# A change to a kernel

A Trainium2 kernel in raw Bass. Each change is traced through the code before it is run; then its result is given, and at the end why.

## The inputs

From the reference program:

~~~python
kernel_name = 'mk_flamingo_gated_d2_seqx_r8_3fe86b'
~~~

The reference program's inputs, by name, type and shape:

~~~text
x: float32 [16, 128, 256]
ctx_2048: float32 [16, 128, 256]
itok_BxS_0_1023: int32 [16, 128]
g_xattn: float32 [2]
g_ffn: float32 [2]
L0_xattn_ssm_kernel: float32 [16, 256]
L0_xattn_D: float32 [16]
L0_ffn_Wr: float32 [16, 256]
L0_ffn_bias: float32 [16]
L0_ffn_Wg: float32 [16, 256, 128]
L0_ffn_Wu: float32 [16, 256, 128]
L0_ffn_Wd: float32 [16, 128, 256]
L0_ffn_sWg: float32 [256, 128]
L0_ffn_sWu: float32 [256, 128]
L0_ffn_sWd: float32 [128, 256]
L1_xattn_W_kvc: float32 [256, 64]
L1_xattn_W_dq: float32 [256, 96]
L1_xattn_W_uq: float32 [96, 2048]
L1_xattn_W_qr: float32 [96, 1024]
L1_xattn_W_uk: float32 [64, 2048]
L1_xattn_W_kr: float32 [64, 64]
L1_xattn_W_uv: float32 [64, 2048]
L1_xattn_W_o: float32 [2048, 256]
L1_ffn_w1: float32 [682, 256]
L1_ffn_w3: float32 [682, 256]
L1_ffn_w2: float32 [256, 682]
~~~

## The kernel

This version passes the check below. Parts that the changes do not touch are left out, as marked.

~~~python
import concourse.bass as bass
from concourse import mybir
from contextlib import ExitStack
B, S, D = 16, 128, 256
NT = 16
DK = D // 128
E, I = 16, 128
NH0, HD0 = 16, 8
NB = 47
H, HD, KVC, QC, R = 16, 128, 64, 96, 64
HID = 682
NC = (HID + 127) // 128
LAST = HID - (NC - 1) * 128
NPAIR = HD0 * (HD0 + 1) // 2
PA = 21
PB = NPAIR - PA
LN_EPS = 1e-5
W_EPS = 1e-9
NEG = -1e30
LOOKBACK = 8
FFN_ROWS = (26, 27)
FFN_SCALE = 24
DVE_SUM = 256
PARTNER = [(i + 16) % 32 for i in range(32)]
SCALE = 1.0 / (HD + R) ** 0.5
C_ID, C_COS, C_SIN, C_K4 = 0, 128, 256, 384
C_TRI, C_THR, C_IOTA, C_BLK, C_UP = 512, 768, 784, 800, 800 + NB
C_J = C_UP + 128
C_B = C_J + HD0
C_TOK = C_B + B
NCF = C_TOK + NT
def flamingo_kernel(nc, x, ctxd, segT, gates, ssm, ssmD, WrT, rbias, Wg, Wu, Wd, sWg, sWu, sWd,
                    Wkvc, Wdq, WuqT, Wqr, WukT, Wkr, WuvT, Wo, w1T, w3T, w2T, constf, out):
    f32, bf16, i32, u32 = mybir.dt.float32, mybir.dt.bfloat16, mybir.dt.int32, mybir.dt.uint32
    ALU = mybir.AluOpType
    ACT = mybir.ActivationFunctionType
    AX = mybir.AxisListType.X
    def diag(d):
        return (d * HD0 - d * (d - 1) // 2) * B
    ctx = ExitStack()
    with ctx:
        def sb(name, shape, dt=f32):
            return ctx.enter_context(nc.sbuf_tensor(name, shape, dt))
        def sem(name):
            return ctx.enter_context(nc.semaphore(name))
# ... lines 46 to 51 left out
        X = sb("X", [128, NT, D])
        XN = sb("XN", [128, NT, D])
        CT = sb("CT", [128, DK, NT, 128])
        QT = sb("QT", [128, DK, NT, 128])
        WE = sb("WE", [128, (DK * E * 2 * I) + E * D])
        WGU = WE[:, 0:DK * E * 2 * I].rearrange("p (k e c) -> p k e c", k=DK, e=E)
        WD = WE[:, DK * E * 2 * I:].rearrange("p (e d) -> p e d", e=E)
# ... lines 59 to 64 left out
        WN = sb("WN", [QC, H // 2, 2, KVC])
        WRA = WE[0:QC, 9216:10240].rearrange("p (m a c) -> p m a c", m=H // 2, a=2)
        R2 = sb("R2", [128, 1536])
        CW = sb("CW", [128, H // 2, D])
# ... lines 69 to 88 left out
        AR = sb("AR", [128, 15872])
        def ar(lo, n):
            return AR[:, lo:lo + n]
        T = ar(0, 4096).rearrange("p (h l) -> p h l", h=NH0)
# ... lines 93 to 99 left out
        RT = ar(6144, 2048)
        SG = 8192
# ... lines 102 to 117 left out
        blkid = CWf[:, 0:16 * NB].bitcast(mybir.dt.float16).rearrange("p (v t n) -> p v t n", v=2, t=NT)
        blk1 = RT[:, 1024:1024 + 16 * NB].bitcast(bf16).rearrange("p (v t n) -> p v t n", v=2, t=NT)
        slf = R2[:, 288:320].rearrange("p (v t) -> p v t", v=2)
        posf = small2[:, 0:32].rearrange("p (v t) -> p v t", v=2)
        blkf = small2[:, 32:64].rearrange("p (v t) -> p v t", v=2)
        SP4 = R2[:, 1024:1536].rearrange("p (v n) -> p v n", v=4)
        Q = WE[:, 0:2048].rearrange("p (u h n) -> p u h n", u=2, h=2)
        P = WE[:, 2048:4096].rearrange("p (u i k) -> p u i k", u=2, i=8)
        PT = WE[:, 4096:6144].rearrange("p (u i k) -> p u i k", u=2, i=8)
        ra = WE[:, 6144:7168].rearrange("p (u n) -> p u n", u=2)
        rbm = WE[:, 7168:8192].rearrange("p (u n) -> p u n", u=2)
        CTf = CT[:, :, :, :].rearrange("p k t n -> p (k t n)")
        QTf = QT[:, :, :, :].rearrange("p k t n -> p (k t n)")
        OT = [v.rearrange("p (m b q) -> p m b q", m=H // 2, b=4) for v in (CTf, QTf)]
# ... lines 132 to 151 left out
        rs = R2[:, 0:16].rearrange("p (u i) -> p u i", u=2)
        nm = R2[:, 16:32].rearrange("p (u i) -> p u i", u=2)
        ri = R2[:, 48:64].rearrange("p (u i) -> p u i", u=2)
        PSt = ctx.enter_context(nc.psum_tensor("PS", [128, 8, 512], f32))
        def bank(k, n=1):
            return PSt[:, k, :] if n == 1 else PSt[:, k:k + n, :]
        Xn = nc.dram_tensor("Xn", [NT * 128, D], f32, kind="Internal").ap()
        YG = nc.dram_tensor("YG", [NB * 128, D], f32, kind="Internal").ap()
        Z = nc.dram_tensor("Z", [NH0, 384], f32, kind="Internal").ap()
        Xm = nc.dram_tensor("Xm", [B, S, D], f32, kind="Internal").ap()
# ... lines 162 to 225 left out
        s.s_ready = sem("s_ready")
        s.q_n = sem("q_n")
# ... lines 228 to 238 left out
        s.p_xp = sem("p_xp")
        s.pv_ready = sem("pv_ready")
        s.pt_sb = sem("pt_sb")
        s.max_ready = sem("max_ready")
        s.exp_done = sem("exp_done")
# ... lines 244 to 275 left out
        s.q_r = sem("q_r")
        s.p_norm = sem("p_norm")
# ... lines 278 to 300 left out
        s.rope_mul = sem("rope_mul")
# ... lines 302 to 304 left out
        gat = [sem(f"gat{i}") for i in range(4)]
# ... lines 306 to 310 left out
        def _(sp):
            def rows_in(c):
                sp.dma_start(X[:, 4 * c:4 * c + 4, :], x[:, 4 * c:4 * c + 4, :]).then_inc(x_in[c], 16)
            def context_in(c):
                sp.dma_start(CT[:, :, 4 * c:4 * c + 4, :], ctxd[:, :, 4 * c:4 * c + 4, :]).then_inc(ctx_in[c], 16)
            def toeplitz_in(c):
                src = bass.AP(Z.tensor, 384 * 4 * c, [[1, 128], [384, 4], [1, 256]])
                sp.dma_start(T[:, 4 * c:4 * c + 4, :], src).then_inc(toep[c], 16)
            sp.dma_start(dsb[:, :], ssmD.unsqueeze(1)).then_inc(s.ssm, 16)
            sp.wait_ge(s.zk_set, 1)
            sp.dma_start(zk[:, 127:383], ssm).then_inc(s.ssm, 16)
# ... lines 322 to 381 left out
        def _(act):
            act.dma_start(CT[:, :, 0:4, :], ctxd[:, :, 0:4, :]).then_inc(ctx_in[0], 16)
            act.dma_start(gt[:, :], gates.unsqueeze(0).to_broadcast([128, 4])).then_inc(s.small, 16)
            def normalise(t, signal):
                nc.scalar.activation(XN[:, t, :], X[:, t, :], ACT.Identity, bias=shift[:, t:t + 1],
                                     scale=rstd[:, t:t + 1]).then_inc(signal, 1)
            def squares(h):
                act.wait_ge(ctx_in[h // 4], 16)
                if h >= 2:
                    act.wait_ge(s.y_ready, h - 1)
                nc.scalar.activation(kv[:, h % 2, :, 0:HD0 * B], CT[:, :, h, :], ACT.Square).then_inc(s.kv_sq, 1)
            squares(0)
            squares(1)
            for c in range(5):
# ... lines 396 to 399 left out
                if c >= 1:
                    for u in (2 * c - 2, 2 * c - 1):
                        act.wait_ge(s.x_xp, u + 1)
                        nc.scalar.activation(QT[:, :, 2 * u:2 * u + 2, :].rearrange("p k t n -> p t k n"),
                                             bank(6 + u % 2).rearrange("p (t k n) -> p t k n", t=2, k=DK), ACT.Copy).then_inc(s.x_T, 1)
                        if u == 1 or u == 4:
                            squares((2, 3)[u // 4])
            act.wait_ge(s.small, 16)
            nc.scalar.activation(tg[:, :], gt[:, :], ACT.Tanh).then_inc(s.tg_ready, 1)
            def shared_parts(g):
                act.wait_ge(s.sh_up, g + 1)
                nc.scalar.activation(shs[:, g, :], bank(2 * (g % 2)), ACT.Silu)
                if g >= 2:
                    act.wait_ge(s.sh_h, g - 1)
                nc.scalar.activation(shu[:, g % 2, :], bank(2 * (g % 2) + 1), ACT.Copy).then_inc(s.sh_copied, 1)
            for t in range(NT):
                if t + 4 < NT:
# ... lines 417 to 419 left out
                if 2 <= t < NT - 2:
                    act.wait_ge(s.res1, t + 3)
                    nc.scalar.activation(QT[:, :, t - 2, :], bank(6 + t % 2)[:, 256:512].rearrange("p (k n) -> p k n", k=DK),
                                         ACT.Copy).then_inc(s.xn2_T, 1)
                if t == NT - 3:
                    shared_parts(0)
            for u in (6, 7):
                act.wait_ge(s.xn2_xp, u - 5)
                nc.scalar.activation(QT[:, :, 2 * u:2 * u + 2, :],
                                     bank(u - 1).rearrange("p (t k n) -> p k t n", t=2, k=DK), ACT.Copy).then_inc(s.xn2_T, 1)
            act.wait_ge(s.max_sub, 1)
            L = RT[:, 0:256]
# ... lines 432 to 434 left out
            for n in range(NB + 4):
                if n < NB:
# ... lines 437 to 439 left out
                    nc.scalar.activation(xgT[:, n % 2, :, :], bank(n % 2)[:, 0:256].rearrange("p (k t) -> p k t", k=DK),
                                         ACT.Copy).then_inc(s.xg_T, 1)
                m = n - 1
                if 0 <= m < NB:
# ... lines 444 to 448 left out
                if m >= 0:
                    act.wait_ge(s.y_sb, m + 1)
                    act.dma_start(YG[m * 128:(m + 1) * 128, :], yb[:, m % 4, :]).then_inc(yg_out[m % 4], 16)
            def latent(g, c):
                if c < 2:
                    act.wait_ge(s.xn3_xp, 2 * g + c + 1)
                    nc.scalar.activation(xbT[:, :, c * 256:(c + 1) * 256], bank(4).rearrange("p (k n) -> p k n", k=DK),
                                         ACT.Copy).then_inc(s.xn3_T, 1)
                else:
                    act.wait_ge(s.qc_ready, g + 1)
                    nc.scalar.activation(qc[g % 2], bank(4)[0:QC, :], ACT.Copy).then_inc(s.qc_sb, 1)
            def q_nope(u):
                act.wait_ge(s.proj_n, u + 1)
                if u >= 2:
                    act.wait_ge(s.s_ready, 2 * u - 2)
                nc.scalar.activation(Q[0:64, u % 2, 0, :], bank(2)[0:64, :], ACT.Copy)
                nc.scalar.activation(Q[64:128, u % 2, 1, :], bank(2)[64:128, :], ACT.Copy).then_inc(s.q_n, 1)
            act.wait_ge(s.ab_w, 8 * 16)
            nc.scalar.activation(Wkrs[:, :], Wkrs[:, :], ACT.Copy, scale=SCALE).then_inc(s.kr_w, 1)
            for c in range(4):
                act.wait_ge(s.kc_ready, c + 1)
                for lo, dst in ((0, K01), (64, K10)):
                    for j4 in range(4):
# ... lines 472 to 476 left out
            for c in range(2):
                act.wait_ge(s.ab_ready, c + 1)
                nc.scalar.activation(WN[:, 4 * c:4 * c + 4, :, :], bank(4 + c)[0:QC, :].rearrange("p (m a c) -> p m a c", a=2, c=KVC),
                                     ACT.Copy, scale=SCALE).then_inc(s.ab_sb, 1)
            for c in range(4):
                act.wait_ge(s.cw_ready, c + 1)
                nc.scalar.activation(CW[:, 2 * c:2 * c + 2, :], bank(6 + c % 2).rearrange("p (m d) -> p m d", m=2),
                                     ACT.Copy).then_inc(s.cw_sb, 1)
            for c in range(2):
                act.wait_ge(s.kt_ready, c + 1)
                nc.scalar.activation(KVr[:, 8 * c:8 * c + 8, :], bank(6 + c).rearrange("p (b c) -> p b c", b=8), ACT.Copy).then_inc(s.kt_sb, 1)
            def split_rows(g, t):
                act.wait_ge(s.xn4_xp, 2 * g + t + 1)
                if g >= 2:
                    act.wait_ge(s.up_ready, NC * (g - 1))
                nc.scalar.activation(xp[g % 2][0][:, :, t * 256:(t + 1) * 256],
                                     bank(t if g else 4).rearrange("p (k n) -> p k n", k=DK), ACT.Copy).then_inc(s.split_hi, 1)
            for c in range(3):
                latent(0, c)
            q_nope(0)
            q_nope(1)
            for u in range(33):
                g, m = u // 8, u % 8
                if u >= 1:
                    act.wait_ge(s.p_xp, u)
                    if u >= 3:
                        act.wait_ge(s.pv_ready, u - 2)
                    nc.scalar.activation(PT[:, (u - 1) % 2], bank(5, 2).rearrange("p a (i q) -> p (a i) q", i=4), ACT.Copy).then_inc(s.pt_sb, 1)
                if u < 32:
                    if u >= 2:
                        act.wait_ge(s.p_xp, u - 1)
                    for a in range(2):
                        act.wait_ge(s.max_ready, 2 * u + a + 1)
                        for b in range(4):
                            i = 4 * a + b
                            ins = nc.scalar.activation(P[:, u % 2, i, :], bank(a)[:, b * 128:(b + 1) * 128], ACT.Exp,
                                                       bias=nm[:, u % 2, i:i + 1], accum_out=rs[:, u % 2, i:i + 1])
                        ins.then_inc(s.exp_done, 1)
                if u + 2 < 32:
                    q_nope(u + 2)
                if u >= 1:
                    act.wait_ge(s.pv_ready, u)
                    if u - 1 >= 16:
                        act.wait_ge(s.op_ready, 8 * ((u - 1) // 8 - 1))
                    nc.scalar.activation(OT[(u - 1) // 8 % 2][:, (u - 1) % 8, :, :], bank(7).rearrange("p (b q) -> p b q", b=4),
                                         ACT.Copy).then_inc(s.ot_ready, 1)
                if g < 3 and m in (2, 4, 5):
                    latent(g + 1, (2, 4, 5).index(m))
                if u in FFN_ROWS:
                    split_rows(0, FFN_ROWS.index(u))
                if 21 <= u < 24:
                    i, w = u - 21, (w1f, w3f, w2f)[u - 21]
                    act.wait_ge(s.w_ffn, 64)
                    w = w.rearrange("p k n -> p (k n)")
                    nc.scalar.activation(wtmp[:, 0:w.shape[1]], w, ACT.Abs, accum_out=small[:, 32 + i:33 + i]).then_inc(s.abs_sum, 1)
                    act.wait_ge(s.abs_sum, i + 1)
            for n in range(4 * NC):
# ... lines 534 to 541 left out
                if g >= 2 and c == 0:
                    act.wait_ge(s.dn_ready, 4 * (g - 1))
                nc.scalar.activation(gs[g % 2][0][0:m, c, :], gg[0:m, n % 2, :], ACT.Copy).then_inc(s.g_hi, 1)
                if c in (1, 2) and g < 3:
                    split_rows(g + 1, c - 1)
        @block.tensor
        def _(pe):
# ... lines 549 to 551 left out
            def transpose_rows(u):
                pe.wait_ge(s.xn1, 2 * u + 2)
                if u >= 2:
                    pe.wait_ge(s.x_T, u - 1)
                for t in range(2):
                    for k in range(DK):
                        ins = tr(bank(6 + u % 2)[:, (2 * t + k) * 128:(2 * t + k + 1) * 128],
                                 XN[:, 2 * u + t, k * 128:(k + 1) * 128], ident)
                ins.then_inc(s.x_xp, 1)
# ... lines 561 to 595 left out
            def shared_up(g):
                if g >= 2:
                    pe.wait_ge(s.sh_copied, g - 1)
                for c in range(2):
                    for k in range(DK):
                        ins = mm(bank(2 * (g % 2) + c), sWgu[:, k, c, :], QT[:, k, 4 * g:4 * g + 4, :].rearrange("p t n -> p (t n)"),
                                 start=(k == 0), stop=(k == DK - 1))
                ins.then_inc(s.sh_up, 1)
# ... lines 604 to 615 left out
            def logits(lo, hi):
                for t in range(lo, hi):
                    for k in range(DK):
                        ins = mm(bank(4)[:, t * E:(t + 1) * E], QT[:, k, t, :], Wr[:, k, :], start=(k == 0), stop=(k == DK - 1))
                return ins
            def shared_down(g):
                pe.wait_ge(s.sh_h, g + 1)
                pe.wait_ge(s.sh_copied, (1, 3, 4, 4)[g])
                for t in range(4):
                    b4 = (4, 0, 2, 4)[g] + t // 2
                    ins = mm(bank(b4)[:, (t % 2) * 256:(t % 2 + 1) * 256], shs[:, g, t * 128:(t + 1) * 128], sWdn[:, :],
                             start=True, stop=True)
                ins.then_inc(s.sh_dn, 1)
# ... lines 629 to 706 left out
                    if m == 0:
                        pe.wait_ge(s.slotsB, 1)
                    if m >= 2:
                        pe.wait_ge(s.y_sb, m - 1)
                    mm(bank(6 + m % 2)[:, 0:D], hT[:, m % 2, :], WD[:, bass.ds(experts.pop(m), 1), :].rearrange("p e d -> p (e d)"),
                       start=True, stop=True).then_inc(s.y_blk, 1)
            LATENT = (2, 4, 5)
            def latent(g, c):
                if g >= 2:
                    pe.wait_ge(s.res3, 8 * (g - 1) + LATENT[c] - 8)
                elif g == 1 and c == 0:
                    pe.wait_ge(s.qc_sb, 1)
                if c < 2:
                    pe.wait_ge(s.xn3, 4 * g + 2 * c + 2)
                    if c:
                        pe.wait_ge(s.xn3_T, 2 * g + c)
                    elif g:
                        pe.wait_ge(s.qc_ready, g)
                    for b in range(2):
                        for k in range(DK):
                            ins = tr(bank(4)[:, k * 256 + b * 128:k * 256 + (b + 1) * 128], xb[:, 2 * c + b, k * 128:(k + 1) * 128], ident)
                    ins.then_inc(s.xn3_xp, 1)
                else:
                    pe.wait_ge(s.xn3_T, 2 * g + 2)
                    for k in range(DK):
                        ins = mm(bank(4)[0:QC, :], Wdqs[:, k, :], xbT[:, k, :], start=(k == 0), stop=(k == DK - 1))
                    ins.then_inc(s.qc_ready, 1)
            def project(u):
                g, m = u // 8, u % 8
                if m == 0:
                    pe.wait_ge(s.qc_sb, g + 1)
                if u:
                    pe.wait_ge(s.q_n, u)
                mm(bank(2), WN[:, m, :, :].rearrange("p a c -> p (a c)"), qc[g % 2], start=True, stop=True).then_inc(s.proj_n, 1)
                if u:
                    pe.wait_ge(s.rope_read, u)
                mm(bank(3), WRA[:, m, :, :].rearrange("p a c -> p (a c)"), qc[g % 2], start=True, stop=True).then_inc(s.proj, 1)
            def scores(u):
                g = u // 8
                pe.wait_ge(s.q_n, u + 1)
                for a, keys in enumerate((K01, K10)):
                    pe.wait_ge(s.q_r, 2 * u + a + 1)
                    if u >= 1:
                        pe.wait_ge(s.exp_done, 2 * u - 1 + a)
                    mm(bank(a), identb, maskb[:, 4 * g:4 * g + 4, :].rearrange("p b k -> p (b k)"), start=True, stop=False)
                    for b in range(4):
                        ins = mm(bank(a)[:, b * 128:(b + 1) * 128], Q[:, u % 2, a, b * 128:(b + 1) * 128], keys[:, 4 * g + b, :],
                                 start=False, stop=(b == 3))
                    ins.then_inc(s.s_ready, 1)
            def transpose_probs(u):
                pe.wait_ge(s.p_norm, u + 1)
                if u == 0:
                    pe.wait_ge(s.kr_mul, 2)
                if u >= 1:
                    pe.wait_ge(s.pt_sb, u)
                for i in range(8):
                    ins = tr(bank(5 + i // 4)[:, (i % 4) * 128:(i % 4 + 1) * 128], P[:, u % 2, i, :], ident)
                ins.then_inc(s.p_xp, 1)
            def attend(u):
                g = u // 8
                pe.wait_ge(s.pt_sb, u + 1)
                if u >= 1:
                    pe.wait_ge(s.ot_ready, u)
                for b in range(4):
                    for a in range(2):
                        ins = mm(bank(7)[64 * a:64 * a + 64, b * 128:(b + 1) * 128], KVr[:, 4 * g + b, :], PT[:, u % 2, 4 * a + b, :],
                                 start=True, stop=True)
                ins.then_inc(s.pv_ready, 1)
            def out_piece(i, b3):
                g, b, half = i // 8, i % 8 // 2, i % 2
                pe.wait_ge(s.ot_ready, 8 * (g + 1))
                for m in range(H // 2):
                    ins = mm(bank(b3)[:, 0:128], OT[g % 2][:, m, b, :], CW[:, m, half * 128:(half + 1) * 128],
                             start=(m == 0), stop=(m == H // 2 - 1))
                ins.then_inc(s.op_ready, 1)
# ... lines 782 to 810 left out
            def keys_rope(c):
                for half in range(2):
                    b = 8 * c + 4 * half
                    ins = mm(bank((0, 5)[c])[64 * half:64 * half + 64, :], Wkrs[:, :], K01[0:64, b:b + 4, :].rearrange("p b s -> p (b s)"),
                             start=True, stop=True)
                ins.then_inc(s.kr_ready, 1)
            def rows(g, t):
                pe.wait_ge(s.xn4, 4 * g + 2 * t + 2)
                if g >= 2:
                    pe.wait_ge(s.split_lo, 2 * (g - 1) + t + 1)
                for b in range(2):
                    for k in range(DK):
                        ins = tr(bank(t if g else 4)[:, k * 256 + b * 128:k * 256 + (b + 1) * 128], x3n[:, 2 * t + b, k * 128:(k + 1) * 128], ident)
                ins.then_inc(s.xn4_xp, 1)
            def up(n):
                g, c = n // NC, n % NC
                m = min(128, HID - c * 128)
                if n >= 2:
                    pe.wait_ge(s.g_ready, n - 1)
                if c == NC - 1:
                    for k in range(DK):
                        for q in range(2):
                            ins = mm(bank(2 + 2 * (n % 2))[0:64 + LAST, :], wlast[:, k, 0:64 + LAST], xp[g % 2][q][:, k, :],
                                     start=(k == 0 and q == 0), stop=(k == DK - 1 and q == 1))
                    ins.then_inc(s.up_ready, 1)
                    return
                for z, w in enumerate((w1q, w3q)):
                    for k in range(DK):
                        for q in range(2):
                            ins = mm(bank(2 + 2 * (n % 2) + z)[0:m, :], w[:, k, c * 128:c * 128 + m], xp[g % 2][q][:, k, :],
                                     start=(k == 0 and q == 0), stop=(k == DK - 1 and q == 1))
                ins.then_inc(s.up_ready, 1)
            def down(g, b):
                pe.wait_ge(s.g_lo, NC * (g + 1))
                if g == 0 and b < 2:
                    pe.wait_ge(s.res3, 31 + b)
                else:
                    pe.wait_ge(s.yout, 4 * g + b - 1)
                for c in range(NC):
                    m = min(128, HID - c * 128)
                    for q, part in enumerate(gs[g % 2]):
                        ins = mm(bank(6 + b % 2)[:, 0:D], part[0:m, c, b * 128:(b + 1) * 128], w2q[0:m, c, :],
                                 start=(c == 0 and q == 0), stop=(c == NC - 1 and q == 1))
                ins.then_inc(s.dn_ready, 1)
            pe.wait_ge(s.kr_w, 1)
            keys_rope(0)
            pe.wait_ge(s.ab_sb, 2)
            keys_rope(1)
            for c in range(3):
                latent(0, c)
            pe.wait_ge(s.qr_w, 16)
            project(0)
            project(1)
            pe.wait_ge(s.mask, 4)
            pe.wait_ge(s.kr_sb, 1)
            pe.wait_ge(s.kt_sb, 2)
            for u in range(33):
                g, m = u // 8, u % 8
                if u == 16:
                    pe.wait_ge(s.kr_sb, 2)
                if u < 32:
                    scores(u)
                if 1 <= u < 32:
                    transpose_probs(u - 1)
                if u >= 9:
                    v = u - 1
                    if v // 8 < 3 and v % 8 in LATENT[0:2]:
                        pe.wait_ge(s.xn3_T, 2 * (v // 8 + 1) + LATENT.index(v % 8) + 1)
                    elif v // 8 < 3 and v % 8 == LATENT[2]:
                        pe.wait_ge(s.qc_sb, v // 8 + 2)
                    elif v == FFN_SCALE:
                        pe.wait_ge(s.scale_sb, 1)
                    elif v in FFN_ROWS:
                        pe.wait_ge(s.split_lo, FFN_ROWS.index(v) + 1)
                    elif v >= 9:
                        pe.wait_ge(s.res3, u - 9)
                    out_piece(u - 9, 4)
                if u == 32:
                    pe.wait_ge(s.ternary, 3)
                    up(0)
                    transpose_probs(31)
                if u + 2 < 32:
                    project(u + 2)
                if u >= 1:
                    attend(u - 1)
                if g < 3 and m in LATENT:
                    latent(g + 1, LATENT.index(m))
                if u in FFN_ROWS:
                    pe.wait_ge(s.res3, u - 8)
                    rows(0, FFN_ROWS.index(u))
                if u == FFN_SCALE:
                    pe.wait_ge(s.abs_sum, 3)
                    pe.wait_ge(s.res3, u - 8)
                    mm(bank(4)[:, 0:3], onesf[:, :], small[:, 32:35], start=True, stop=True).then_inc(s.scale_r, 1)
            for n in range(4 * NC):
                g, c = n // NC, n % NC
# ... lines 907 to 935 left out
        def _(pool):
# ... lines 937 to 942 left out
            def rsqrt(lo, n, wait, value, signal, shifted=False):
                pool.wait_ge(wait, value)
                nc.gpsimd.tensor_scalar(rstd[:, lo:lo + n], mv[:, lo:lo + n, 1], LN_EPS, None, ALU.add).then_inc(s.pool, 1)
                done[0] += 1
                pool.wait_ge(s.pool, done[0])
                ins = tt(rstd[:, lo:lo + n], rstd[:, lo:lo + n], mhalf[:, lo:lo + n], ALU.pow)
                if not shifted:
                    ins.then_inc(signal, 1)
                    return
                ins.then_inc(s.pool, 1)
                nc.gpsimd.tensor_scalar(shift[:, lo:lo + n], mv[:, lo:lo + n, 0], -1.0, None, ALU.mult).then_inc(s.pool, 1)
                done[0] += 2
                pool.wait_ge(s.pool, done[0])
                tt(shift[:, lo:lo + n], shift[:, lo:lo + n], rstd[:, lo:lo + n], ALU.mult).then_inc(signal, n)
            def products(h):
                pool.wait_ge(ctx_in[h // 4], 16)
                if h == 2:
                    pool.wait_ge(s.kv_first, 1)
                if h >= 2:
                    pool.wait_ge(s.y_ready, h - 1)
                for d in range(1, HD0):
                    n = (HD0 - d) * B
                    ins = tt(kv[:, h % 2, :, diag(d):diag(d) + n], CT[:, :, h, 0:n], CT[:, :, h, d * B:], ALU.mult)
                ins.then_inc(s.kv_ready, 1)
# ... lines 967 to 979 left out
            pool.wait_ge(s.blocks, 1)
            tt(blkid[:, 1], blk1[:, 1], cf[:, C_TOK:C_TOK + NT].unsqueeze(2).to_broadcast([128, NT, NB]), ALU.mult).then_inc(s.blocks2, 1)
            pool.wait_ge(s.pos, 1)
            for v in range(4):
# ... lines 984 to 997 left out
            pool.wait_ge(s.slotsB, 1)
            def gather(b):
                if b >= 4:
                    pool.wait_ge(s.res2, b - 3)
                for q in range(2):
                    pool.indirect_dma_start(out=gb[:, b % 4, q, :], out_offset=None, in_=YG,
                                            in_offset=bass.IndirectOffsetOnAxis(ap=slotB[:, q, b:b + 1], axis=0)).then_inc(gat[b % 4], 16)
            for b in range(4):
                gather(b)
            for b in range(4):
                rsqrt(b, 1, s.ln3_stats, b + 1, s.rstd3)
            for u in range(32):
                v = u - 2
                if 0 <= v < 24 and v % 8 < 4:
                    b = 4 * (v // 8 + 1) + v % 8
                    rsqrt(b, 1, s.ln3_stats, b + 1, s.rstd3)
                    pool.wait_ge(s.rstd3, b + 1)
                if v in (17, 25):
                    rsqrt(v // 8 * 4 - 8, 4, s.d_stats, v // 8 - 1, s.rstd4)
                    pool.wait_ge(s.rstd4, v // 8 - 1)
                pool.wait_ge(s.rope_mul, u + 1)
                if 1 <= u < 25 and (u - 1) % 8 < 4:
                    b = 4 * ((u - 1) // 8 + 1) + (u - 1) % 8
                    pool.wait_ge(gat[b % 4], 32 * (b // 4 + 1))
                if u >= 2:
                    pool.wait_ge(s.s_ready, 2 * u - 2)
                tt(Q[64:128, u % 2, 0, :], ra[64:128, u % 2, :], rbm[64:128, u % 2, :], ALU.add).then_inc(s.q_r, 1)
                pool.wait_ge(s.q_r, 2 * u + 1)
                tt(Q[0:64, u % 2, 1, :], ra[0:64, u % 2, :], rbm[0:64, u % 2, :], ALU.add).then_inc(s.q_r, 1)
                pool.wait_ge(s.q_r, 2 * u + 2)
                if 0 <= v + 2 < 24 and (v + 2) % 8 < 4:
                    gather(4 * ((v + 2) // 8 + 1) + (v + 2) % 8)
            rsqrt(8, 4, s.d_stats, 3, s.rstd4)
            rsqrt(12, 4, s.d_stats, 4, s.rstd4)
        @block.vector
        def _(dve):
            tt = nc.vector.tensor_tensor
            ts = nc.vector.tensor_scalar
# ... lines 1036 to 1038 left out
            def link(ins):
                steps[0] += 1
                ins.then_inc(s.dve, 1)
                dve.wait_ge(s.dve, steps[0])
            def stats(t, wait_last, signal):
                link(nc.vector.bn_stats(st[:, t, :], X[:, t, :]))
                ins = nc.vector.bn_aggr(mv[:, t, :], st[:, t, :])
                if signal is not None:
                    ins.then_inc(signal, 1)
            def normalise(t, dst):
                return ts(dst, X[:, t, :], mv[:, t, 0:1], rstd[:, t:t + 1], ALU.subtract, ALU.mult)
            def both(first, step, n):
                (part, parts), (half, halves) = first.ap[0], first.ap[1]
                return bass.AP(first.tensor, first.offset, [[part, parts], [half, halves], [step, 2], [1, n]])
            nc.vector.memset(zk[:, :], 0.0).then_inc(s.zk_set, 1)
            dve.wait_ge(s.ssm, 32)
            tt(zk[:, 127:128], zk[:, 127:128], dsb[:, :], ALU.add).then_inc(s.zk_d, 1)
            for c in range(4):
                dve.wait_ge(x_in[c], 16)
# ... lines 1058 to 1070 left out
            L = RT[:, 0:256].rearrange("p (t e) -> p t e", t=NT)
            for h in range(NT + 1):
# ... lines 1073 to 1092 left out
                if 0 <= t < NT:
                    if t == 0:
                        dve.wait_ge(s.tg_ready, 1)
                    dve.wait_ge(s.out_ready, t + 1)
                    stt(X[:, t, :], bank(6 + t % 2)[:, 0:256], tg[:, 0:1], X[:, t, :], ALU.mult, ALU.add).then_inc(s.res1, 1)
                if h < NT:
                    dve.wait_ge(s.prod_raw, h + 1)
                    tt(prod[:, h % 2, 0, 0:512], prod[:, h % 2, 0, 0:512], prod[:, h % 2, 0, 512:1024], ALU.add)
                    tt(prod[:, h % 2, 1, 0:DVE_SUM], prod[:, h % 2, 1, 0:DVE_SUM], prod[:, h % 2, 1, 512:512 + DVE_SUM],
                       ALU.add).then_inc(s.prod_ready, 1)
                if 0 <= t < NT:
                    dve.wait_ge(s.res1, t + 1)
# ... lines 1105 to 1107 left out
            tt(L, bank(4)[:, 0:256].rearrange("p (t e) -> p t e", t=NT), rb[:, :].unsqueeze(1).to_broadcast([128, NT, E]),
               ALU.add).then_inc(s.lg_sb, 1)
            dve.wait_ge(s.lg_sb, 1)
            def ob(ap):
                return ap.unsqueeze(2).to_broadcast([128, 16, 16])
            def mb(ap):
                return ap.unsqueeze(1).to_broadcast([128, 16, 16])
# ... lines 1115 to 1136 left out
            nc.vector.memset(Mb[:, NT, :], 0.0)
            tt(Mb[:, 0:NT, :], oh[:, 0], oh[:, 1], ALU.add).then_inc(s.onehot, 1)
            link(tt(m16, top[:, :, 0], top[:, :, 1], ALU.add))
            link(ts(m16, m16, W_EPS, None, ALU.add))
# ... lines 1141 to 1155 left out
            link(tt(en_, sb_, nb_, ALU.add))
            stt(Rb, mb(sb_), 128.0, rank, ALU.mult, ALU.add).then_inc(s.cnt_read, 1)
            dve.wait_ge(s.cnt_read, 1)
            for v in range(2):
# ... lines 1160 to 1180 left out
            def shared_residual(g):
                dve.wait_ge(s.sh_dn, g + 1)
                for c in range(2):
                    t = 4 * g + 2 * c
                    ins = stt(X[:, t:t + 2, :], bank((4, 0, 2, 4)[g] + c).rearrange("p (t d) -> p t d", t=2), tg[:, 2:3],
                              X[:, t:t + 2, :], ALU.mult, ALU.add)
                ins.then_inc(s.sh_res, 1)
# ... lines 1188 to 1203 left out
            def mask(c, step):
                d = R2[:, 0:512].rearrange("p (b k) -> p b k", b=4)
                if step == 0:
                    link(tt(d, cf[:, C_K4:C_K4 + 128].unsqueeze(1).to_broadcast([128, 4, 128]),
                            segf[:, 4 * c:4 * c + 4].unsqueeze(2).to_broadcast([128, 4, 128]), ALU.subtract))
                elif step == 1:
                    link(tt(d, d, d, ALU.mult))
                else:
                    ts(maskb[:, 4 * c:4 * c + 4, :], d, (LOOKBACK / 2.0) ** 2, NEG, ALU.is_gt, ALU.mult).then_inc(s.mask, 1)
                    dve.wait_ge(s.mask, c + 1)
            dve.wait_ge(s.seg, 16)
            link(nc.vector.tensor_copy(segf[:, :], segi[:, :]))
            for n in range(NB + 2):
# ... lines 1217 to 1230 left out
                if 0 <= m < NB:
# ... lines 1232 to 1234 left out
                    nc.vector.tensor_copy(yb[:, m % 4, :], bank(6 + m % 2)[:, 0:D]).then_inc(s.y_sb, 1)
            def combine(b):
                dve.wait_ge(gat[b % 4], 32 * (b // 4 + 1))
                if b == 0:
                    dve.wait_ge(s.xin, 8 * 16)
                link(stt(X[:, b, :], gb[:, b % 4, 0, :], wcB[:, 0, b:b + 1], X[:, b, :], ALU.mult, ALU.add))
                stt(X[:, b, :], gb[:, b % 4, 1, :], wcB[:, 1, b:b + 1], X[:, b, :], ALU.mult, ALU.add).then_inc(s.res2, 1)
                dve.wait_ge(s.res2, b + 1)
                stats(b, None, s.ln3_stats)
            def row(b):
                dve.wait_ge(s.rstd3, b + 1)
                if b >= 4:
                    dve.wait_ge(s.xn3_xp, 2 * (b // 4))
                normalise(b, xb[:, b % 4, :]).then_inc(s.xn3, 1)
            def rope(u):
                dve.wait_ge(s.proj, u + 1)
                if u >= 2:
                    dve.wait_ge(s.q_r, 2 * u - 2)
                for dst, w in ((rbm, sinT), (ra, cosT)):
                    ins = tt(dst[:, u % 2, :].rearrange("p (b s) -> p b s", b=4), bank(3).rearrange("p (b s) -> p b s", b=4),
                             w.unsqueeze(1).to_broadcast([128, 4, 128]), ALU.mult)
                ins.then_inc(s.rope_read, 1)
                dve.wait_ge(s.rope_read, u + 1)
                nc.vector.stream_shuffle(rbm[:, u % 2, :], rbm[:, u % 2, :], PARTNER).then_inc(s.rope_mul, 1)
            def residual(i, b3):
                b, half = 4 * (i // 8) + i % 8 // 2, i % 2
                dve.wait_ge(s.op_ready, i + 1)
                x_ = X[:, b, half * 128:(half + 1) * 128]
                stt(x_, bank(b3)[:, 0:128], tg[:, 1:2], x_, ALU.mult, ALU.add).then_inc(s.res3, 1)
                if half:
                    dve.wait_ge(s.res3, i + 1)
                    stats(b, None, s.d_stats if b % 4 == 3 else None)
            sc = small[:, 40:43]
            def scales():
                dve.wait_ge(s.scale_r, 1)
                ts(sc, bank(4)[:, 0:3], 1.0 / (HID * D), None, ALU.mult).then_inc(s.scale_sb, 1)
                dve.wait_ge(s.scale_sb, 1)
                link(ts(small[:, 43:46], sc, 0.5, None, ALU.mult))
                link(ts(small[:, 46:49], sc, -0.5, None, ALU.mult))
                link(nc.vector.reciprocal(small[:, 50:51], sc[:, 0:1]))
                link(ts(small[:, 50:51], small[:, 50:51], 0.5, None, ALU.mult))
                link(tt(small[:, 49:50], sc[:, 0:1], sc[:, 1:2], ALU.mult))
                link(tt(small[:, 49:50], small[:, 49:50], sc[:, 2:3], ALU.mult))
                link(ts(small[:, 49:50], small[:, 49:50], tg[:, 3:4], 2.0, ALU.mult, ALU.mult))
            def ternary(i, half):
                w, q, n = ((w1f, w1q, DK * HID), (w3f, w3q, DK * HID), (w2f, w2q, NC * D))[i]
                w, q = w.rearrange("p k n -> p (k n)"), q.rearrange("p k n -> p (k n)")
                low = wtmp[:, 0:n]
                if not half:
                    link(ts(low, w, small[:, 46 + i:47 + i], None, ALU.is_lt))
                    return
                stt(q, w, small[:, 43 + i:44 + i], low, ALU.is_gt, ALU.subtract).then_inc(s.ternary, 1)
                dve.wait_ge(s.ternary, i + 1)
            turned = [R2[:, 64 + 512 * z:576 + 512 * z] for z in range(2)]
            def rope_keys(c):
                dve.wait_ge(s.kr_ready, c + 1)
                for z, w in enumerate((cosT, sinT)):
                    ins = tt(turned[z].rearrange("p (b s) -> p b s", b=4),
                             bank((0, 5)[c]).rearrange("p (b s) -> p b s", b=4), w.unsqueeze(1).to_broadcast([128, 4, 128]), ALU.mult)
                ins.then_inc(s.kr_mul, 1)
                dve.wait_ge(s.kr_mul, c + 1)
                link(nc.vector.stream_shuffle(turned[1], turned[1], PARTNER))
                for half in range(2):
                    b, k = 8 * c + 4 * half, 64 * half
                    for lo, dst in ((64, K01), (0, K10)):
                        ins = tt(dst[lo:lo + 64, b:b + 4, :].rearrange("p b s -> p (b s)"), turned[0][k:k + 64, :],
                                 turned[1][k:k + 64, :], ALU.add)
                ins.then_inc(s.kr_sb, 1)
                dve.wait_ge(s.kr_sb, c + 1)
            def rows(g):
                dve.wait_ge(s.rstd4, g + 1)
                if g >= 1:
                    dve.wait_ge(s.xn4_xp, 2 * g)
                for b in range(4):
                    normalise(4 * g + b, x3n[:, b, :]).then_inc(s.xn4, 1)
            def split_rows(g, t):
                h = slice(t * 256, (t + 1) * 256)
                dve.wait_ge(s.split_hi, 2 * g + t + 1)
                tt(xp[g % 2][1][:, :, h], bank(t if g else 4).rearrange("p (k n) -> p k n", k=DK), xp[g % 2][0][:, :, h],
                   ALU.subtract).then_inc(s.split_lo, 1)
            def output(g, b, b3):
                dve.wait_ge(s.dn_ready, 4 * g + b + 1)
                stt(X[:, 4 * g + b, :], bank(b3)[:, 0:D], small[:, 49:50], X[:, 4 * g + b, :], ALU.mult, ALU.add).then_inc(s.yout, 1)
            for b in range(4):
                combine(b)
            for b in range(4):
                row(b)
            rope_keys(0)
            rope(0)
            rope(1)
            for u in range(33):
                if u < 32:
                    for a in range(2):
                        h = slice(4 * a, 4 * a + 4)
                        dve.wait_ge(s.s_ready, 2 * u + a + 1)
                        red(nm[:, u % 2, h], bank(a).rearrange("p (i k) -> p i k", i=4), AX, ALU.max, negate=True).then_inc(s.max_ready, 1)
                if u == 0:
                    rope_keys(1)
                if u < 24 and u % 8 < 4:
                    combine(4 * (u // 8 + 1) + u % 8)
                if u == FFN_SCALE + 1:
                    scales()
                if u >= 9:
                    residual(u - 9, 4)
                if 0 <= u - 1 < 24 and (u - 1) % 8 < 4:
                    row(4 * ((u - 1) // 8 + 1) + (u - 1) % 8)
                if u == FFN_ROWS[0] - 1:
                    rows(0)
                if u < 32:
                    dve.wait_ge(s.exp_done, 2 * u + 2)
                    link(nc.vector.reciprocal(ri[:, u % 2, :], rs[:, u % 2, :]))
                    tt(P[:, u % 2], P[:, u % 2], ri[:, u % 2, :].unsqueeze(2).to_broadcast([128, 8, 128]), ALU.mult).then_inc(s.p_norm, 1)
                if u + 2 < 32:
                    rope(u + 2)
                if u == 19:
                    nc.vector.memset(w2f[:, NC - 1, :], 0.0).then_inc(s.w_abs, 1)
                if u in FFN_ROWS:
                    split_rows(0, FFN_ROWS.index(u))
                if u == FFN_SCALE + 7:
                    link(nc.vector.memset(wlast, 0.0))
# ... lines 1355 to 1379 left out
_OUT = (B, S, D)
def _rotation_order():
    import numpy as np
    r = np.arange(R)
    return r % 16 + 16 * (r // 32) + R // 2 * (r % 32 // 16)
# ... lines 1385 to 1404 left out
def kernel(x, ctx_2048, itok_BxS_0_1023, g_xattn, g_ffn, L0_xattn_ssm_kernel, L0_xattn_D, L0_ffn_Wr, L0_ffn_bias,
# ... lines 1406 to 1412 left out
    def t(a):
        return np.ascontiguousarray(np.asarray(a).T)
    def tiles(a):
        return np.ascontiguousarray(np.asarray(a).reshape(B, NH0, HD0, D).transpose(2, 0, 1, 3)).reshape(128, NT, D)
    def back(a, axis):
        a = np.asarray(a)
        halves = a.reshape(a.shape[:axis] + (DK, 128) + a.shape[axis + 1:])
        return np.ascontiguousarray(np.flip(halves, axis + 1)).reshape(a.shape)
# ... lines 1421 to 1431 left out
    for name, a in given.items():
        a = np.ascontiguousarray(a)
        arrays[f"in_{name}"] = a
        args.append(nc.dram_tensor(f"in_{name}", a.shape, mybir.dt.from_np(a.dtype), kind="ExternalInput").ap())
    args.append(nc.dram_tensor("out_0", _OUT, mybir.dt.float32, kind="ExternalOutput").ap())
# ... lines 1437 to 1440 left out
~~~

## The check

Each version is built for the chip and then run in the instruction-level simulator with its race detector on. The run must end, and the outputs must be finite and agree with the reference within bounds. A version can fail by a data race, a semaphore race, a deadlock, NaN or inf, wrong values, a read of memory that it has not written, or a refusal by the build. The simulator fills memory that was never written with NaN and refuses most reads of bytes that still belong to an earlier tile. The race detector takes semaphore waits and drains, with what follows from them, as order. Queue order serves between TensorE's matmuls and transposes, except in the row-tile case below; on another engine it does not order a compute instruction's write after an earlier compute instruction's read, whatever the distance. It also counts as data races, when nothing orders them, two engines on one PSUM bank and 32-partition quadrant, reads included; two matmuls from different row tiles of one tiling mode into one bank and quadrant; and two Pool instructions in which different Q7 cores both read or both write the same 16 partitions, the cores being counted from each operand's start partition. A wait on an engine's compute instruction covers its earlier compute instructions. Most reads of SBUF or PSUM bytes last written under another tensor's name are refused, padding included.

## Change 1, to the kernel above

~~~diff
--- before.py
+++ after.py
@@ -21,6 +21,8 @@
 FFN_ROWS = (26, 27)
 FFN_SCALE = 24
 DVE_SUM = 256
+AHEAD = 3
+LATENT = (1, 3, 4)
 PARTNER = [(i + 16) % 32 for i in range(32)]
 SCALE = 1.0 / (HD + R) ** 0.5
 C_ID, C_COS, C_SIN, C_K4 = 0, 128, 256, 384
@@ -121,7 +123,7 @@
         posf = small2[:, 0:32].rearrange("p (v t) -> p v t", v=2)
         blkf = small2[:, 32:64].rearrange("p (v t) -> p v t", v=2)
         SP4 = R2[:, 1024:1536].rearrange("p (v n) -> p v n", v=4)
-        Q = WE[:, 0:2048].rearrange("p (u h n) -> p u h n", u=2, h=2)
+        Qb = [WE[:, o:o + 1024].rearrange("p (h n) -> p h n", h=2) for o in (0, 1024, 10240)]
         P = WE[:, 2048:4096].rearrange("p (u i k) -> p u i k", u=2, i=8)
         PT = WE[:, 4096:6144].rearrange("p (u i k) -> p u i k", u=2, i=8)
         ra = WE[:, 6144:7168].rearrange("p (u n) -> p u n", u=2)
@@ -459,10 +461,10 @@
                     nc.scalar.activation(qc[g % 2], bank(4)[0:QC, :], ACT.Copy).then_inc(s.qc_sb, 1)
             def q_nope(u):
                 act.wait_ge(s.proj_n, u + 1)
-                if u >= 2:
-                    act.wait_ge(s.s_ready, 2 * u - 2)
-                nc.scalar.activation(Q[0:64, u % 2, 0, :], bank(2)[0:64, :], ACT.Copy)
-                nc.scalar.activation(Q[64:128, u % 2, 1, :], bank(2)[64:128, :], ACT.Copy).then_inc(s.q_n, 1)
+                if u >= AHEAD:
+                    act.wait_ge(s.s_ready, 2 * (u - AHEAD) + 2)
+                nc.scalar.activation(Qb[u % AHEAD][0:64, 0, :], bank(2)[0:64, :], ACT.Copy)
+                nc.scalar.activation(Qb[u % AHEAD][64:128, 1, :], bank(2)[64:128, :], ACT.Copy).then_inc(s.q_n, 1)
             act.wait_ge(s.ab_w, 8 * 16)
             nc.scalar.activation(Wkrs[:, :], Wkrs[:, :], ACT.Copy, scale=SCALE).then_inc(s.kr_w, 1)
             for c in range(4):
@@ -493,15 +495,10 @@
                                      bank(t if g else 4).rearrange("p (k n) -> p k n", k=DK), ACT.Copy).then_inc(s.split_hi, 1)
             for c in range(3):
                 latent(0, c)
-            q_nope(0)
-            q_nope(1)
+            for u in range(AHEAD):
+                q_nope(u)
             for u in range(33):
                 g, m = u // 8, u % 8
-                if u >= 1:
-                    act.wait_ge(s.p_xp, u)
-                    if u >= 3:
-                        act.wait_ge(s.pv_ready, u - 2)
-                    nc.scalar.activation(PT[:, (u - 1) % 2], bank(5, 2).rearrange("p a (i q) -> p (a i) q", i=4), ACT.Copy).then_inc(s.pt_sb, 1)
                 if u < 32:
                     if u >= 2:
                         act.wait_ge(s.p_xp, u - 1)
@@ -512,16 +509,21 @@
                             ins = nc.scalar.activation(P[:, u % 2, i, :], bank(a)[:, b * 128:(b + 1) * 128], ACT.Exp,
                                                        bias=nm[:, u % 2, i:i + 1], accum_out=rs[:, u % 2, i:i + 1])
                         ins.then_inc(s.exp_done, 1)
-                if u + 2 < 32:
-                    q_nope(u + 2)
+                if u >= 1:
+                    act.wait_ge(s.p_xp, u)
+                    if u >= 3:
+                        act.wait_ge(s.pv_ready, u - 2)
+                    nc.scalar.activation(PT[:, (u - 1) % 2], bank(5, 2).rearrange("p a (i q) -> p (a i) q", i=4), ACT.Copy).then_inc(s.pt_sb, 1)
+                if u + AHEAD < 32:
+                    q_nope(u + AHEAD)
                 if u >= 1:
                     act.wait_ge(s.pv_ready, u)
                     if u - 1 >= 16:
                         act.wait_ge(s.op_ready, 8 * ((u - 1) // 8 - 1))
                     nc.scalar.activation(OT[(u - 1) // 8 % 2][:, (u - 1) % 8, :, :], bank(7).rearrange("p (b q) -> p b q", b=4),
                                          ACT.Copy).then_inc(s.ot_ready, 1)
-                if g < 3 and m in (2, 4, 5):
-                    latent(g + 1, (2, 4, 5).index(m))
+                if g < 3 and m in LATENT:
+                    latent(g + 1, LATENT.index(m))
                 if u in FFN_ROWS:
                     split_rows(0, FFN_ROWS.index(u))
                 if 21 <= u < 24:
@@ -710,7 +712,6 @@
                         pe.wait_ge(s.y_sb, m - 1)
                     mm(bank(6 + m % 2)[:, 0:D], hT[:, m % 2, :], WD[:, bass.ds(experts.pop(m), 1), :].rearrange("p e d -> p (e d)"),
                        start=True, stop=True).then_inc(s.y_blk, 1)
-            LATENT = (2, 4, 5)
             def latent(g, c):
                 if g >= 2:
                     pe.wait_ge(s.res3, 8 * (g - 1) + LATENT[c] - 8)
@@ -750,7 +751,7 @@
                         pe.wait_ge(s.exp_done, 2 * u - 1 + a)
                     mm(bank(a), identb, maskb[:, 4 * g:4 * g + 4, :].rearrange("p b k -> p (b k)"), start=True, stop=False)
                     for b in range(4):
-                        ins = mm(bank(a)[:, b * 128:(b + 1) * 128], Q[:, u % 2, a, b * 128:(b + 1) * 128], keys[:, 4 * g + b, :],
+                        ins = mm(bank(a)[:, b * 128:(b + 1) * 128], Qb[u % AHEAD][:, a, b * 128:(b + 1) * 128], keys[:, 4 * g + b, :],
                                  start=False, stop=(b == 3))
                     ins.then_inc(s.s_ready, 1)
             def transpose_probs(u):
@@ -859,8 +860,8 @@
             for c in range(3):
                 latent(0, c)
             pe.wait_ge(s.qr_w, 16)
-            project(0)
-            project(1)
+            for u in range(AHEAD):
+                project(u)
             pe.wait_ge(s.mask, 4)
             pe.wait_ge(s.kr_sb, 1)
             pe.wait_ge(s.kt_sb, 2)
@@ -870,8 +871,6 @@
                     pe.wait_ge(s.kr_sb, 2)
                 if u < 32:
                     scores(u)
-                if 1 <= u < 32:
-                    transpose_probs(u - 1)
                 if u >= 9:
                     v = u - 1
                     if v // 8 < 3 and v % 8 in LATENT[0:2]:
@@ -888,9 +887,10 @@
                 if u == 32:
                     pe.wait_ge(s.ternary, 3)
                     up(0)
-                    transpose_probs(31)
-                if u + 2 < 32:
-                    project(u + 2)
+                if u >= 1:
+                    transpose_probs(u - 1)
+                if u + AHEAD < 32:
+                    project(u + AHEAD)
                 if u >= 1:
                     attend(u - 1)
                 if g < 3 and m in LATENT:
@@ -1006,27 +1006,27 @@
                 gather(b)
             for b in range(4):
                 rsqrt(b, 1, s.ln3_stats, b + 1, s.rstd3)
+            gather(4)
+            gather(5)
             for u in range(32):
                 v = u - 2
                 if 0 <= v < 24 and v % 8 < 4:
                     b = 4 * (v // 8 + 1) + v % 8
                     rsqrt(b, 1, s.ln3_stats, b + 1, s.rstd3)
                     pool.wait_ge(s.rstd3, b + 1)
+                v = u - 3
                 if v in (17, 25):
                     rsqrt(v // 8 * 4 - 8, 4, s.d_stats, v // 8 - 1, s.rstd4)
                     pool.wait_ge(s.rstd4, v // 8 - 1)
                 pool.wait_ge(s.rope_mul, u + 1)
-                if 1 <= u < 25 and (u - 1) % 8 < 4:
-                    b = 4 * ((u - 1) // 8 + 1) + (u - 1) % 8
-                    pool.wait_ge(gat[b % 4], 32 * (b // 4 + 1))
-                if u >= 2:
-                    pool.wait_ge(s.s_ready, 2 * u - 2)
-                tt(Q[64:128, u % 2, 0, :], ra[64:128, u % 2, :], rbm[64:128, u % 2, :], ALU.add).then_inc(s.q_r, 1)
+                if u >= AHEAD:
+                    pool.wait_ge(s.s_ready, 2 * (u - AHEAD) + 2)
+                tt(Qb[u % AHEAD][64:128, 0, :], ra[64:128, u % 2, :], rbm[64:128, u % 2, :], ALU.add).then_inc(s.q_r, 1)
                 pool.wait_ge(s.q_r, 2 * u + 1)
-                tt(Q[0:64, u % 2, 1, :], ra[0:64, u % 2, :], rbm[0:64, u % 2, :], ALU.add).then_inc(s.q_r, 1)
+                tt(Qb[u % AHEAD][0:64, 1, :], ra[0:64, u % 2, :], rbm[0:64, u % 2, :], ALU.add).then_inc(s.q_r, 1)
                 pool.wait_ge(s.q_r, 2 * u + 2)
-                if 0 <= v + 2 < 24 and (v + 2) % 8 < 4:
-                    gather(4 * ((v + 2) // 8 + 1) + (v + 2) % 8)
+                if 2 <= u < 24 and u % 8 < 4:
+                    gather(4 * (u // 8 + 1) + u % 8)
             rsqrt(8, 4, s.d_stats, 3, s.rstd4)
             rsqrt(12, 4, s.d_stats, 4, s.rstd4)
         @block.vector
@@ -1320,6 +1320,7 @@
             for b in range(4):
                 row(b)
             rope_keys(0)
+            combine(4)
             rope(0)
             rope(1)
             for u in range(33):
@@ -1328,24 +1329,24 @@
                         h = slice(4 * a, 4 * a + 4)
                         dve.wait_ge(s.s_ready, 2 * u + a + 1)
                         red(nm[:, u % 2, h], bank(a).rearrange("p (i k) -> p i k", i=4), AX, ALU.max, negate=True).then_inc(s.max_ready, 1)
+                if u + 2 < 32:
+                    rope(u + 2)
                 if u == 0:
                     rope_keys(1)
-                if u < 24 and u % 8 < 4:
-                    combine(4 * (u // 8 + 1) + u % 8)
+                if u < 32:
+                    dve.wait_ge(s.exp_done, 2 * u + 2)
+                    link(nc.vector.reciprocal(ri[:, u % 2, :], rs[:, u % 2, :]))
+                    tt(P[:, u % 2], P[:, u % 2], ri[:, u % 2, :].unsqueeze(2).to_broadcast([128, 8, 128]), ALU.mult).then_inc(s.p_norm, 1)
+                if u + 1 < 24 and (u + 1) % 8 < 4:
+                    combine(4 * ((u + 1) // 8 + 1) + (u + 1) % 8)
                 if u == FFN_SCALE + 1:
                     scales()
                 if u >= 9:
                     residual(u - 9, 4)
-                if 0 <= u - 1 < 24 and (u - 1) % 8 < 4:
-                    row(4 * ((u - 1) // 8 + 1) + (u - 1) % 8)
+                if u < 24 and u % 8 < 4:
+                    row(4 * (u // 8 + 1) + u % 8)
                 if u == FFN_ROWS[0] - 1:
                     rows(0)
-                if u < 32:
-                    dve.wait_ge(s.exp_done, 2 * u + 2)
-                    link(nc.vector.reciprocal(ri[:, u % 2, :], rs[:, u % 2, :]))
-                    tt(P[:, u % 2], P[:, u % 2], ri[:, u % 2, :].unsqueeze(2).to_broadcast([128, 8, 128]), ALU.mult).then_inc(s.p_norm, 1)
-                if u + 2 < 32:
-                    rope(u + 2)
                 if u == 19:
                     nc.vector.memset(w2f[:, NC - 1, :], 0.0).then_inc(s.w_abs, 1)
                 if u in FFN_ROWS:
~~~

### Trace

1. Hunks in order.
 - Constants: `AHEAD = 3`, and `LATENT = (1, 3, 4)` made shared.
 - `Q` becomes `Qb`, three pieces of `WE` at columns 0, 1024 and 10240.
 - ACT: `q_nope` uses slot `u % AHEAD`; the prologue makes three; the exps now precede the `PT` copy; `latent` moves to m = 1, 3, 4.
 - PE: the local `LATENT` goes; `scores` reads `Qb`; three projections run first; `transpose_probs` follows `out_piece`; `project(u + AHEAD)`.
 - Pool: `gather(4)` and `gather(5)` run early; the rstd4 trips move to u = 20 and 28; the `gat` wait is removed; adds go into `Qb`; gathers run for u >= 2.
 - DVE: `combine(4)` runs early; `rope(u + 2)` and the normalisation move up; `combine` and `row` run one trip earlier.

2. Space for the third slot. `WE` has 2*16*2*128 + 16*256 = 12288 columns. The slot is 10240..11264, in bounds and directly after `WRA` (9216:10240). These columns belonged to `WD`. ACT writes them in `q_nope(2)` after `proj_n` >= 3, which PE raises after its `WD` matmuls. Pool writes them at u=2 after `rope_mul` >= 3, which follows `proj` >= 3. The old readers are therefore finished. Aliases on left-out lines cannot be judged. No printed alias meets these columns.

3. Are all bytes of a slot written before `scores`? ACT writes [0:64, h=0] and [64:128, h=1]; Pool writes [64:128, h=0] and [0:64, h=1]. PE waits `q_n` >= u+1 and `q_r` >= 2u+1, then 2u+2. All four quarters are covered. Reuse at u=3 waits `s_ready` >= 2, both halves of scores(0). At u=31 it waits 58, scores(28). Both writers have that wait.

4. Projection banks. project(2) waits `q_n` >= 2 and `rope_read` >= 2, both available from the prologue. project(3) at PE u=0 waits `q_n` >= 3 from the ACT prologue and `rope_read` >= 3 from rope(2) at DVE u=0. rope(2) needs `proj` >= 3 and `q_r` >= 2, and neither depends on project(3). project(4) at PE u=1 needs q_nope(3), which ACT runs at u=0 after exp(0). The last, project(31), is at u=28. Banks 2 and 3 are overwritten only after their reads.

5. Exps before the `PT` copy. At u=2, exp needs `p_xp` >= 1, from PE u=1. Of the exps, scores(2) before it needs only `exp_done` 3 and 4, from exp(1). No cycle arises. `P` and `rs` are protected by p_xp <- p_norm. `nm` is rewritten only after DVE waited on the exp of u-2. `ri` at u is ordered behind the multiply of u-2 through exp_done <- p_xp <- p_norm.

6. The latent schedule. latent(1,0) at PE u=1 wants `xn3` >= 6, rows 4 and 5, from DVE u=0 and u=1. row(4) wants `rstd3` 5 from the start of Pool u=2; Pool u=1 needs only rope(1), and `ln3_stats` 5 comes from the early combine(4). row(5) wants Pool u=3, whose predecessor needs rope(2) from DVE u=0. latent(1,1) at u=3 wants 8 rows, ending with row(7) at DVE u=3. At u=9, latent(2,0) wants `res3` >= 1 and rows 8 and 9; residual(0) precedes row(9) on DVE. The general row at DVE u needs Pool u+1 finished, hence rope(u+1) from DVE u-1. No cycle.

7. Bank 4. After latent at v=9, out_piece waits `xn3_T` >= 5; after v=12 it waits `qc_sb` >= 3. A latent at u=12 waits `res3` >= 4, matching out_piece(3) just issued. The first out_piece at u=9 is covered by project(8) at PE u=5, which waited `qc_sb` >= 2. `qc[0]` is rewritten at ACT u=12, after PE's earlier projections, by `qc_ready`.

8. Gathers. gather(6) at Pool u=2 needs rope_mul 3, from DVE u=0; combine(6) is at DVE u=1. gather(8) at Pool u=8 needs rope(8) from DVE u=6; combine(8) is at DVE u=7. Reuse of gb waits `res2` >= b-3, which implies the preceding `gat` wait on DVE, so the increments stay separated.

9. What did the removed Pool wait protect? It stood directly before the adds whose operands start at partition 64. Now gather(6) at Pool u=2 can be unfinished at the u=3 adds: these wait rope_mul 4, raised before combine(6). If the indirect DMA's offset read counts as a Pool core access, cores counted from partition 64 would meet it unordered. The Trainium skill's DMA page says Q7 cores generate SWDGE descriptors and SDMA engines move the bytes. The adds touch neither `slotB`, `gb` nor `YG`. The bytes are disjoint; whether the offset read is counted by core is not shown. This remains a real doubt.

10. Other Pool neighbours. The two adds are separated by `q_r` waits. Loop rsqrts are followed by `rstd3` or `rstd4` waits. rsqrt(3) is ordered before the u=0 adds through row(3) and rope(0). At u=20, `d_stats` 1 came at DVE u=16; at u=28, `d_stats` 2 came at u=24. rows(0) at u=25 has its rstd4.

11. DVE and late trips. `ra` and `rbm` are rewritten after `q_r` >= 2u+2. rope_keys(1) still precedes the transposes through `kr_mul` 2. scales at u=25 meets PE u=24. At PE u=26, rows waits `res3` >= 18 from DVE u=26, before its split_rows. At u=32, up(0) uses banks 2 and 3, whose last reads precede `q_n` 32 and `q_r` 64.

12. Weighing. No cycle, stale slot or wrong count was found. The riskiest new access is the third `Qb` slot, closed by `s_ready` >= 2(u-AHEAD)+2 on both writers and by `proj_n` and `rope_mul` at first use. The chief doubt is the removed `gat` wait, which would be a data race if offset reads are counted by core; hidden aliases come next. The forecast leans to a pass.

Verdict before the run: it passes the check (chance of passing: 57 in 100).

### Result

The version failed with a data race.

~~~text
RaceCondition: Serialization hazard (Pool instruction with Q7 core 4 reading SBUF partitions 64-79 then Pool instruction with Q7 core 0 reading SBUF partitions 64-79): the earlier instruction completes at semaphore $247 >= 64 and engine Pool has only waited for $247 >= 32 when the current instruction issues; two Q7 cores both reading, or both writing, the same 16 SBUF partitions at the same time can corrupt data and hang the Pool engine (seen on trn2 hardware). Make the Pool engine wait for the earlier instruction's completion before it issues the current one.
Earlier instruction:
I-6806 :  PL DMACopy out=[dt.float32@AR_set+6912:[[15872, 128], [1, 256]]] in=[dt.float32@YG_set:[[256, 6016], [1, 256]], dt.int32@slotB_set+21:[[32, 128], [1, 1]], R[Pool_last_index_6804]] queue=qPoolDynamic mode=Copy oob_is_err=True cce_op=AluOpType.bypass single_packet=False ant_dge_precooked=False  update:S[gat1]+=16
Current instruction:
I-6808 :  PL TensorTensor wait:S[rope_mul]>=1 out=[dt.float32@WE_set+786432:[[12288, 64], [1, 512]]] in=[dt.float32@WE_set+792576:[[12288, 64], [1, 512]], dt.float32@WE_set+793600:[[12288, 64], [1, 512]]] op=AluOpType.add  update:S[q_r]++1
~~~

## Trying a fix

Step 9 names this fault; here gather(5), `slotB` offset 21 = 16 + 5, completes at `gat1` 64, but Pool holds only 32 when the u=0 add starts from partition 64. Pool must wait for both early gathers before the loop, and for each loop gather before the next trip's adds.

~~~diff
--- before.py
+++ after.py
@@ -1009,4 +1009,6 @@
             gather(4)
             gather(5)
+            pool.wait_ge(gat[0], 64)
+            pool.wait_ge(gat[1], 64)
             for u in range(32):
                 v = u - 2
@@ -1020,4 +1022,7 @@
                     pool.wait_ge(s.rstd4, v // 8 - 1)
                 pool.wait_ge(s.rope_mul, u + 1)
+                if 3 <= u < 25 and (u - 1) % 8 < 4:
+                    b = 4 * ((u - 1) // 8 + 1) + (u - 1) % 8
+                    pool.wait_ge(gat[b % 4], 32 * (b // 4 + 1))
                 if u >= AHEAD:
                     pool.wait_ge(s.s_ready, 2 * (u - AHEAD) + 2)
~~~

Gathers 4 and 5 finish before any add, and gathers 6 to 15 finish before the adds of the following trip. The new waits depend only on gathers already issued, so they close no cycle; later increments of each `gat` follow them in Pool order. The early gathers and early `combine` stay. The remaining risk is a hidden alias of columns 10240 to 11264, or another fault that the first one masked. Chance of passing: 80 in 100.

The patched version passed the check.

The run confirms the cause and the cure, though not on a chip. "Pool must wait for both early gathers" is too strong: `combine(4)` waits for `gat[0]` >= 64 before `rope(0)` raises `rope_mul`, so the `gat[0]` wait is redundant. The early gathers stay. What is given up is the overlap of a pending gather with the next adds. The two hunks were not run separately.

## Why change 1 failed

The rule is in the check's text: two Pool instructions may not have different Q7 cores read the same 16 partitions unordered, the cores being counted from each operand's start partition. In the first kernel every loop gather was waited for at the next trip, before the adds. A chip is at risk: the hazard is real on trn2, though core 4's part in the offset read rests on the message.

The trace in hindsight. Step 9 found the removed wait and an unordered pair, `gather(6)` against the u=3 adds, then left it as "whether the offset read is counted by core is not shown". The gather is issued by Pool and reads `slotB[:, q, b:b + 1]` on all 128 partitions, while the inputs of the first add start at 64. Disjoint bytes do not matter to the rule, so "The bytes are disjoint" was no defence.

Step 9 also began one case late. `gather(5)` is pending at u=0, because `combine(5)` comes only inside DVE's loop. Step 8 started at `gather(6)` and never timed the two hoisted gathers against the first adds. Step 12 then leaned to a pass with an open race in hand.

The `gather(6)` pair, likely a second instance of the fault (not run alone), is absent from the patched version: at u=3 Pool waits for `gat[2]` >= 64.

To carry over. When a Pool indirect DMA is moved or its completion wait removed, compare its offset operand's start partition with those of the inputs of the Pool compute instructions that may run while it is pending. If different Q7 cores would read the same 16 partitions, find what orders the DMA's full count before the first of them, even where the bytes are disjoint. That may be a wait by Pool itself or, as for `gather(4)`, one that follows from another engine's wait.
